# A change to a kernel

A Trainium2 kernel in raw Bass. Each change is traced through the code before it is run; then its result is given, and at the end why.

## The inputs

The reference program's inputs, by name, type and shape:

~~~text
L0_attn_x: float32 [32, 256, 128]
L0_attn_wq: float32 [128, 1024]
L0_attn_wk_down: float32 [128, 64]
L0_attn_wv_down: float32 [128, 64]
L0_attn_wk_up: float32 [32, 128]
L0_attn_wv_up: float32 [32, 128]
L0_attn_wo: float32 [1024, 128]
L0_ffn_switch_w: float32 [128, 8]
L0_ffn_switch_b: float32 [8]
L0_ffn_w1: float32 [8, 128, 512]
L0_ffn_b1: float32 [8, 512]
L0_ffn_w2: float32 [8, 512, 128]
L0_ffn_b2: float32 [8, 128]
L1_attn_w_qkv: float32 [384, 128]
L1_attn_w_out: float32 [128, 128]
L1_attn_b_out: float32 [128]
L1_ffn_w_gate: int32 [384, 128]
L1_ffn_w_up: int32 [384, 128]
L1_ffn_w_down: int32 [128, 384]
L2_attn_ln_gamma: float32 [128]
L2_attn_ln_beta: float32 [128]
L2_attn_W_in: float32 [128, 512]
L2_attn_b_in: float32 [512]
L2_attn_conv_w: float32 [256, 3]
L2_attn_conv_b: float32 [256]
L2_attn_W_delta: float32 [256, 256]
L2_attn_b_delta: float32 [256]
L2_attn_W_out: float32 [256, 128]
L2_attn_b_out: float32 [128]
L2_ffn_W1: float32 [8, 512, 128]
L2_ffn_b1: float32 [8, 512]
L2_ffn_W2: float32 [8, 128, 512]
L2_ffn_b2: float32 [8, 128]
L3_attn_w_in: float32 [256, 128]
L3_attn_b_in: float32 [256]
L3_attn_w_a: float32 [128, 1, 32]
L3_attn_b_a: float32 [128]
L3_attn_w_b: float32 [128, 1, 32]
L3_attn_b_b: float32 [128]
L3_attn_w_out: float32 [128, 256]
L3_attn_b_out: float32 [128]
L3_ffn_wqkv: float32 [2, 128, 1536]
L3_ffn_q_scale: float32 [2, 64]
L3_ffn_k_scale: float32 [2, 64]
L3_ffn_wo: float32 [2, 512, 128]
L3_ffn_ln_g: float32 [2, 128]
L3_ffn_ln_b: float32 [2, 128]
L3_ffn_w1: float32 [2, 128, 682]
L3_ffn_b1: float32 [2, 682]
L3_ffn_w2: float32 [2, 341, 128]
L3_ffn_b2: float32 [2, 128]
~~~

## The kernel

This version passes the check below. Parts that the changes do not touch are left out, as marked.

~~~python
from contextlib import ExitStack
import numpy as np
import concourse.bass as bass
from concourse import mybir
F32 = mybir.dt.float32
I32 = mybir.dt.int32
ALU = mybir.AluOpType
ACT = mybir.ActivationFunctionType
AX = mybir.AxisListType
P = 128
B, T = 32, 256
N = B * T
C = 512
ROUNDS = N // (2 * C)
PAIRS = B // 2
# ... lines 16 to 18 left out
HEADS, N_KV, LAT = 8, 2, 32
# ... lines 20 to 22 left out
TAPS3, DEPTH, DH, WINDOW, HID3 = 32, 2, 64, 64, 341
QKV = 3 * HEADS * DH
BLK = 32
class Step:
    def __init__(self, sem, by):
        self.sem, self.by, self.base, self.per = sem, by, by * PRIME, 0
        self.inc = (sem, by)
    def at(self, i, n=0):
# ... lines 31 to 41 stand in the diff
            STEPS[name].per = 0
STEPS = {}
NUMBER = []
COMPUTE = [
    "mean", "centered", "squared", "variance", "deviation", "logged", "scaled", "normed", "copied",
# ... lines 47 to 53 left out
def cols(i, u, width, parts=2):
    return bass.ds(i * (parts * width) + u * width, width)
def build(nc, a, out):
    ctx = ExitStack()
    with ctx:
        def keep(name, shape, dt=F32):
            return ctx.enter_context(nc.sbuf_tensor(name, shape, dt))
        STEPS.clear()
        NUMBER.clear()
        for n in COMPUTE:
            STEPS[n] = Step(ctx.enter_context(nc.semaphore(n)), 1)
        for n in MOVES:
# ... lines 66 to 72 stand in the diff
            "causal": keep("causal", [P, 2, T]),
            "band": keep("band", [P, 2, T]),
            "eps": keep("eps", [P, 1]),
            "half": keep("minus_half", [P, 16]),
        }
        ps = ctx.enter_context(nc.psum_tensor("banks", [P, 8, C], F32))
# ... lines 79 to 97 left out
def on_chip(nc, mem):
    NUMBER.append(len(NUMBER))
    return lambda name, *shape, dt=F32: mem.enter_context(nc.sbuf_tensor(f"{name}_{NUMBER[-1]}", list(shape), dt))
def bank(ps, n, *shape):
    size = int(np.prod(shape))
    v = ps[:, n, 0:size]
    if len(shape) == 1:
        return v
    names = "abc"[:len(shape)]
    return v.rearrange(f"p ({' '.join(names)}) -> p {' '.join(names)}", **dict(zip(names[1:], shape[1:])))
def start(nc, m, a):
    S = STEPS
    with nc.Block() as block:
        @block.sync
        def _(sp):
            for step in S.values():
                sp.sem_inc(step.sem, step.base)
        @block.gpsimd
# ... lines 116 to 121 stand in the diff
            pool.memset(m["band"][:], 0.0).then_inc(S["g1"].sem, 1)
            pool.wait_ge(S["g1"].sem, PRIME + 2)
            pool.affine_select(out=m["ident"][:], in_=m["ident"][:], compare_op=ALU.not_equal, fill=1.0,
                               base=0, pattern=[[-1, P]], channel_multiplier=1)
            for qb in range(2):
                pool.affine_select(out=m["causal"][:, qb, :], in_=m["causal"][:, qb, :], compare_op=ALU.is_ge,
                                   fill=NEG, base=qb * P, pattern=[[-1, T]], channel_multiplier=1)
                last = pool.affine_select(out=m["band"][:, qb, :], in_=m["band"][:, qb, :], compare_op=ALU.is_ge,
                                          fill=NEG, base=qb * P, pattern=[[-1, T]], channel_multiplier=1)
            last.then_inc(S["g1"].sem, 1)
# ... lines 132 to 137 left out
def load(nc, pairs):
    S = STEPS
    with nc.Block() as block:
        @block.sync
        def _(sp):
            for dst, src in pairs:
                sp.dma_start(dst, src).then_inc(S["loaded"].sem, 16)
            sp.wait_ge(S["loaded"].sem, S["loaded"].base + 16 * len(pairs))
# ... lines 146 to 149 left out
    S = STEPS
# ... lines 151 to 153 left out
        with Stage(R, silu=2, weighed=2, added=2), nc.Block() as block:
# ... lines 155 to 159 left out
                        act.wait_ge(S["first"].sem, PRIME)
# ... lines 161 to 171 left out
                        sp.wait_ge(S["first"].sem, PRIME)
# ... lines 173 to 175 left out
    S = STEPS
# ... lines 177 to 181 left out
def layer_norm(nc, ps, m, src, dst, affine=None, shifted=False):
    S, W = STEPS, 4
    R = N // (W * C)
    with ExitStack() as mem:
        buf = on_chip(nc, mem)
        xc, sq, sd = buf("ln_xc", P, W, C), buf("ln_sq", P, W, C), buf("ln_sd", P, W, C)
# ... lines 188 to 195 left out
        with Stage(R, mean=W, centered=W, squared=W, variance=W, logged=W, deviation=W, scaled=W, normed=W,
# ... lines 197 to 200 left out
                    pool.memset(hs[:], 0.0).then_inc(S["first"].sem, 1)
                    pool.wait_ge(S["first"].sem, S["first"].base + 1)
# ... lines 203 to 220 left out
            def _(act):
                act.preload_act_table_set("natural_log_exp_and_others")
                with act.Fori(0, R) as i:
                    for u in range(W):
                        act.wait_ge(*S["centered"].at(i, u))
                        act.wait_ge(*S["variance"].at(i, u - W))
                        act.activation(sq[:, u], xc[:, u], ACT.Square).then_inc(*S["squared"].inc)
                    for u in range(W):
# ... lines 229 to 233 left out
                        act.activation(sd[:, u], sd[:, u], ACT.Exp, scale=-0.5).then_inc(*S["deviation"].inc)
            @block.vector
            def _(dve):
                with dve.Fori(0, R) as i:
                    for u in range(W):
                        dve.wait_ge(*S["mean"].at(i, u))
                        dve.wait_ge(*S["normed"].at(i, u - W))
                        if shifted:
                            dve.wait_ge(*S["copied"].at(i, u))
                        dve.tensor_tensor(xc[:, u], source(i, u), ps[:, u, :], ALU.subtract)\
                            .then_inc(*S["centered"].inc)
                    for u in range(W):
                        dve.wait_ge(*S["deviation"].at(i, u))
                        if affine:
                            dve.tensor_tensor(xc[:, u], xc[:, u], sd[:, u], ALU.mult).then_inc(*S["scaled"].inc)
                            dve.wait_ge(*S["scaled"].at(i, u))
                            dve.tensor_scalar(dst[:, cols(i, u, C, W)], xc[:, u], gb[:, 0:1], gb[:, 1:2], ALU.mult,
                                              ALU.add).then_inc(*S["normed"].inc)
                        else:
                            dve.tensor_tensor(dst[:, cols(i, u, C, W)], xc[:, u], sd[:, u], ALU.mult)\
                                .then_inc(*S["normed"].inc)
        skip(affine is None, R, "scaled", W)
        skip(not shifted, R, "copied", W)
        if shifted:
            S["first"].base += 1
# ... lines 259 to 278 stand in the diff
        self.ps, self.m, self.mask, self.scale, self.dv, self.k_tile, self.v_at = ps, m, mask, scale, dv, k_tile, v_at
# ... lines 280 to 289 stand in the diff
        self.o = buf("attended_tok", P, 2, HEADS * dv)
    def pe_step(self, pe, i, t, ready):
        S, ps = STEPS, self.ps
        if t < 16:
            u, qb, par, pp = UNITS[t]
            rows, nk = slice(64 * par, 64 * par + 64), P * (qb + 1)
            if t % 8 == 0:
                for what in ready(i, u):
                    pe.wait_ge(*what)
            pe.wait_ge(*S["masked"].at(i, t - 2))
            for a, tile, head in heads_of(pp, par):
# ... lines 301 to 307 stand in the diff
            pe.wait_ge(*S["turned_sb"].at(i, n - 2))
# ... lines 309 to 317 stand in the diff
            if n % 4 == 0:
                pe.wait_ge(*S["attended"].at(i, n // 4 - 2))
            for a, tile, head in heads_of(pp, par):
                at = self.v_at(head)
                for kb in range(qb + 1):
                    mm = pe.matmul(ps[:, 4 + qb, head * self.dv:(head + 1) * self.dv],
                                   self.pt[:, n % 2, (2 * a + kb) * P:(2 * a + kb + 1) * P],
                                   self.v[:, u, kb, at:at + self.dv], start=(kb == 0), stop=(kb == qb))
            mm.then_inc(*S["mixed"].inc)
    def act_step(self, act, i, t):
        S, ps = STEPS, self.ps
        if t < 16:
# ... lines 330 to 344 stand in the diff
            act.wait_ge(*S["mixed"].at(i, n - 2))
            nk = P * (qb + 1)
            act.activation(self.pt[:, n % 2].rearrange("p (a k) -> p a k", a=2)[:, :, 0:nk],
# ... lines 348 to 354 stand in the diff
            dve.reciprocal(self.rs[:, u, qb], self.sums[:, u, qb]).then_inc(*S["rowsum"].inc)
            dve.wait_ge(*S["rowsum"].at(i, n // 4))
            dve.wait_ge(*S["projected"].at(*self.o_read(i, n // 4)))
            dve.tensor_tensor(self.o[:, qb].rearrange("p (h d) -> p h d", h=HEADS),
# ... lines 359 to 375 stand in the diff
    with ExitStack() as mem:
        buf = on_chip(nc, mem)
        wqt, wkut, wvut, wo = buf("wqt", P, HEADS, P), buf("wkut", P, LAT), buf("wvut", P, LAT), buf("wo0", P, HEADS, P)
        wkd, wvd = buf("wkd", P, N_KV * LAT), buf("wvd", P, N_KV * LAT)
        wq, wk, wv = buf("wq_lat", P, HEADS, 64), buf("wk_lat", P, N_KV, 2, 64), buf("wo_lat", P, 2, P)
        xf, ot = buf("xf", P, 2, T), buf("ot", P, 2, 2, T)
        core = Core(nc, ps, m, mem, m["causal"], float(P) ** -0.5, LAT, lambda tile: tile // 2,
# ... lines 383 to 386 left out
        with Stage(1, prep=1, prep_sb=2), nc.Block() as block:
# ... lines 388 to 396 left out
            def _(dve):
                dve.memset(wq[:], 0.0)
                dve.memset(wk[:], 0.0).then_inc(*S["prep_sb"].inc)
                dve.wait_ge(*S["prep_sb"].at(0, 0))
                dve.wait_ge(*S["prep"].at(0, 0))
                dve.tensor_copy(wq[:, :, 0:LAT], bank(ps, 0, HEADS, LAT))
                dve.tensor_copy(wv[:], bank(ps, 1, 2, P))
# ... lines 404 to 451 stand in the diff
                last = dve.tensor_copy(core.kt[:, u].rearrange("p a t -> p (a t)"), src)
            elif k == 3:
                last = dve.tensor_copy(core.v[:, u].rearrange("p a t -> p (a t)"), src[:, 0:P])
            elif k == 4:
                last = dve.tensor_copy(ot[:, u].rearrange("p a t -> p (a t)"), src)
# ... lines 457 to 499 stand in the diff
    with ExitStack() as mem:
        buf = on_chip(nc, mem)
        w1, w2 = buf("w1e", P, EXPERTS, FF0), buf("w2e", P, EXPERTS, FT, P)
        b1, b2 = buf("b1e", P, EXPERTS, FT), buf("b2e", EXPERTS, P)
# ... lines 504 to 507 left out
        xf, lg, ex, r1 = buf("xf", P, 2, C), buf("lg", P, 2, 4, 8), buf("ex", P, 2, 4, 8), buf("r1", P, 2, 4, 4)
# ... lines 509 to 515 left out
        with Stage(R, copied=2, projected=2, prep=2, prep_sb=2, v1=2, v2=2, v3=2, v4=2, v5=2, v6=2, v7=2, v8=2,
# ... lines 517 to 519 left out
            def _(pool):
                pool.iota(rank_i[:], pattern=[[-1, EXPERTS]], base=EXPERTS, channel_multiplier=0)
                pool.memset(pick[:], 0.0).then_inc(S["g5"].sem, 1)
                pool.wait_ge(S["g5"].sem, S["g5"].base + 1)
# ... lines 524 to 526 left out
                with pool.Fori(0, R) as i:
                    for u in range(2):
                        pool.wait_ge(*S["m3"].at(i, HID * (u + 1) - 1 - 2 * HID))
                        pool.wait_ge(S["first"].sem, PRIME)
                        pool.tensor_copy(xf[:, u], m["xn"][:, cols(i, u, C)]).then_inc(*S["copied"].inc)
            @block.tensor
            def _(pe):
                pe.wait_ge(S["g5"].sem, S["g5"].base + 2)
# ... lines 535 to 635 left out
    S = STEPS
    with ExitStack() as mem:
        buf = on_chip(nc, mem)
        wq, wout, bout, blocks = buf("wqkv1", P, 3 * P), buf("wout1", P, P), buf("bout1", P, 1), buf("blocks", P, P)
        xf, ks, kx, kp = buf("xf", P, 2, T), buf("k_min", P, 2, 2, P), buf("k_exp", P, 2, 2, P), buf("k_phi", P, 2, 2, P)
        va = buf("v_one", P, 2, 2, P + 1)
        qs, qx, qp = buf("q_min", P, 2, T), buf("q_exp", P, 2, T), buf("q_phi", P, 2, T)
        kv, kd = buf("kv_heads", P, 2, P), buf("k_heads", P, 2, P)
        z, y = buf("z_inv", P, 2, T), buf("y1", P, 2, T)
        load(nc, [(wq[:], a["L1_attn_w_qkv"]), (wout[:], a["L1_attn_w_out"]), (bout[:], column(a["L1_attn_b_out"]))])
        with Stage(PAIRS, copied=2, projected=2, m1=2, m2=2, m3=2, m4=2, v1=2, v2=2, v3=2, v4=2, v5=2, v6=2, v7=2,
                   v8=2, a1=2, a2=2, a3=2, a4=2), nc.Block() as block:
# ... lines 648 to 663 left out
                        pool.wait_ge(S["first"].sem, PRIME)
                        pool.tensor_copy(xf[:, u], m["xn"][:, cols(i, u, T)]).then_inc(*S["copied"].inc)
# ... lines 666 to 712 left out
                        act.wait_ge(S["first"].sem, PRIME)
# ... lines 714 to 722 left out
                        dve.tensor_scalar(ks[:, u], k_ps, 0.0, None, ALU.min).then_inc(*S["v1"].inc)
# ... lines 724 to 751 left out
def integer_ffn(nc, ps, m, a):
    S, R = STEPS, ROUNDS
    FT = HID1 // P
    with ExitStack() as mem:
        buf = on_chip(nc, mem)
        raw = buf("raw", P, 3, HID1, dt=I32)
# ... lines 758 to 762 left out
        with Stage(R, up=2 * FT, act_a=2 * FT, gated=2 * FT, m1=2 * FT, silu=2, weighed=2, added=2), nc.Block() as block:
# ... lines 764 to 810 left out
    S, R = STEPS, ROUNDS
    IT = INNER // P
    with ExitStack() as mem:
        buf = on_chip(nc, mem)
# ... lines 815 to 932 left out
    S = STEPS
# ... lines 934 to 936 left out
        buf = on_chip(nc, mem)
# ... lines 938 to 941 left out
        with Stage(R, fetched0=4, fetched1=4, m1=2, v1=2, m2=4, silu=4, weighed=4, added=4), nc.Block() as block:
# ... lines 943 to 954 left out
                            sp.wait_ge(S["first"].sem, PRIME)
# ... lines 956 to 990 left out
                        dve.tensor_copy(wc[:, u], ps[:, u, 0:P]).then_inc(*S["v1"].inc)
# ... lines 992 to 998 left out
def conv_mixer(nc, ps, m, a):
    S = STEPS
    SEQS, K = 8, T // BLK
    R = B // SEQS
    SETS, CS = 4, 8
    with ExitStack() as mem:
        buf = on_chip(nc, mem)
# ... lines 1006 to 1022 left out
        W = 3 * BLK
# ... lines 1024 to 1032 left out
        with Stage(R, m1=8, a1=8, v1=8, m2=8, v2=8, a2=4, v3=4, v4=8, m3=4, a3=4), nc.Block() as block:
# ... lines 1034 to 1070 left out
                        act.wait_ge(S["first"].sem, PRIME)
# ... lines 1072 to 1074 left out
            def _(dve):
                with dve.Fori(0, R) as i:
                    for z in range(8):
                        dve.wait_ge(*S["a1"].at(i, z))
                        seqs = zt[:, z % 2, :, z // 2 * 2:z // 2 * 2 + 2, 1:K + 1]
                        dve.transpose(seqs.rearrange("p c b k -> p b k c"),
                                      zb[:, z % 2].rearrange("p (b k t) -> p b k t", b=2, k=K)[:, :, :, ::-1])\
                            .then_inc(*S["v1"].inc)
                    for g in range(SETS):
                        for q in range(2):
# ... lines 1085 to 1087 left out
                            dve.tensor_tensor(cc[:, g % 2, q].rearrange("p (c n) -> p c n", c=CS),
                                              bank(ps, 2 + n % 4, CS, SEQS * K),
                                              bt[:, q, g * CS:(g + 1) * CS].unsqueeze(2)
                                              .to_broadcast([P, CS, SEQS * K]), ALU.add).then_inc(*S["v2"].inc)
                        dve.wait_ge(*S["a2"].at(i, g))
                        for q in range(2):
                            last = dve.tensor_tensor(zt[:, q, g * CS:(g + 1) * CS, :, 1:K + 1],
# ... lines 1095 to 1097 left out
                        last.then_inc(*S["v3"].inc)
# ... lines 1099 to 1105 left out
def local_attention(nc, ps, m, a, layer):
    S = STEPS
    QW = HEADS * DH
    with ExitStack() as mem:
        buf = on_chip(nc, mem)
        wqkv, wo = buf("wqkv3", P, QKV), buf("wo3", P, 4, P)
        rope, tab, qks = buf("rope", P, 2, 4, DH), buf("rope_scaled", P, 2, 4, DH), buf("qk_scale", P, 2, DH)
        hf, qk, sq = buf("hf", P, 2, 1, T), buf("qk_raw", P, 2, 2 * QW), buf("qk_sq", P, 2 * QW)
        st, tw, ot = buf("qk_rot", P, 2, 2 * QW), buf("qk_cross", P, 2, 2 * QW), buf("ot", P, 4, T)
        ss, rn = buf("sumsq", P, 2, 16), buf("rnorm", P, 2, 16)
        core = Core(nc, ps, m, mem, m["band"], 8.0, DH, lambda tile: tile, lambda head: head * DH)
# ... lines 1117 to 1127 stand in the diff
        def freed(i, n):
            x = order[n]
            name, mine = ("freed_act", by_act) if x in by_act else ("freed_dve", by_dve)
            return S[name].at(i, mine.index(x) - (len(mine) if n < 0 else 0))
        core.o_read = lambda i, w: (i, at["ot", w - 2] if w >= 2 else at["ot", w + 2] - len(order))
        def pe_event(pe, i, x):
            kind, r = x
            e = at[x]
            o = ps[:, 6 + e % 2]
# ... lines 1137 to 1148 stand in the diff
            elif kind == "ot":
                pe.wait_ge(*S["attended"].at(i, r))
# ... lines 1151 to 1157 stand in the diff
        def dve_event(dve, i, x):
            kind, r = x
            src = ps[:, 6 + at[x] % 2]
# ... lines 1161 to 1167 stand in the diff
                last = dve.tensor_copy(ot[:, :, r % 2 * P:(r % 2 + 1) * P], bank(ps, 6 + at[x] % 2, 4, P))
            else:
# ... lines 1170 to 1184 stand in the diff
                pool.memset(hf[:], 0.0).then_inc(S["g5"].sem, 1)
                for tb in range(2):
                    for w in range(2):
                        pool.tensor_tensor(tab[:, tb, 2 * w], rope[:, tb, 2 * w], qks[:, w], ALU.mult)
                        last = pool.tensor_tensor(
                            tab[:, tb, 2 * w + 1].rearrange("p (a d) -> p a d", a=2),
                            rope[:, tb, 2 * w + 1].rearrange("p (a d) -> p a d", a=2),
# ... lines 1192 to 1287 stand in the diff
    FT = 3
    with ExitStack() as mem:
        buf = on_chip(nc, mem)
        w1, w2, b1, b2 = buf("w1t", P, 2, FT, P), buf("w2t", P, FT, P), buf("b1t", P, 2, FT), buf("b2t", P, 1)
        gg, hd = buf("gelu_g", P, 2, C), buf("hid3", P, 2, C)
        load(nc, [(w1[:], a["L3_ffn_w1"][layer]), (w2[:], a["L3_ffn_w2"][layer].rearrange("(f p) d -> p f d", p=P)),
                  (b1[:], a["L3_ffn_b1"][layer]), (b2[:], column(a["L3_ffn_b2"][layer]))])
        with Stage(R, up=2 * FT, act_a=2 * FT, gated=2 * FT, m1=2 * FT, added=2), nc.Block() as block:
# ... lines 1296 to 1315 left out
            def _(act):
                with act.Fori(0, R) as i:
                    for h in range(2 * FT):
                        act.wait_ge(*S["up"].at(i, h))
                        act.wait_ge(*S["gated"].at(i, h - 2))
                        act.activation(gg[:, h % 2], ps[:, 2 * (h % 2) + 1, :], ACT.Gelu,
                                       bias=b1[:, 1, h % FT:h % FT + 1]).then_inc(*S["act_a"].inc)
# ... lines 1323 to 1336 left out
    half = np.arange(0, DH, 2, dtype=np.float32)
    t = np.arange(T, dtype=np.float32)
    freqs = t[:, None] * (1.0 / 10000.0 ** (half / DH))[None, :].astype(np.float32)
    base = (half + 0.4 * DH) / (1.4 * DH)
    scale = base[None, :] ** ((t - T // 2) / float(WINDOW // 2))[:, None]
    freqs, scale = np.concatenate([freqs, freqs], -1), np.concatenate([scale, scale], -1)
# ... lines 1343 to 1380 left out
~~~

## The check

Each version is built for the chip and then run in the instruction-level simulator with its race detector on. The run must end, and the outputs must be finite and agree with the reference within bounds. A version can fail by a data race, a semaphore race, a deadlock, NaN or inf, wrong values, a read of memory that it has not written, or a refusal by the build. The simulator fills memory that was never written with NaN and refuses most reads of bytes that still belong to an earlier tile.

## Change 1, to the kernel above

~~~diff
--- before.py
+++ after.py
@@ -31,11 +31,12 @@
         first = self.base + (n + 1) * self.by
         return (self.sem, i * (self.per * self.by) + first)
 class Stage:
-    def __init__(self, rounds, **per):
-        self.rounds, self.per = rounds, per
+    def __init__(self, rounds, early=(), **per):
+        self.rounds, self.early, self.per = rounds, early, per
     def __enter__(self):
         for name, per in self.per.items():
             STEPS[name].per = per
+            STEPS[name].base += (name in self.early) * per * STEPS[name].by
     def __exit__(self, *_):
         for name, per in self.per.items():
             STEPS[name].base += self.rounds * per * STEPS[name].by
@@ -66,7 +67,7 @@
             STEPS[n] = Step(ctx.enter_context(nc.semaphore(n)), 16)
         m = {
             "x": keep("x_res", [P, N]),
-            "xn": keep("xn", [P, N]),
+            "xn": keep("xn", [P, N + T]),
             "s": keep("s_branch", [P, N]),
             "ident": keep("ident", [P, P]),
             "mean": keep("mean_matrix", [P, P]),
@@ -116,6 +117,7 @@
         def _(pool):
             pool.memset(m["ident"][:], 0.0).then_inc(S["g1"].sem, 1)
             pool.memset(m["mean"][:], 1.0 / P)
+            pool.memset(m["xn"][:, N:], 0.0)
             pool.memset(m["eps"][:], EPS)
             pool.memset(m["half"][:], -0.5)
             pool.memset(m["causal"][:], 0.0)
@@ -259,20 +261,35 @@
 def skip(unused, rounds, name, per):
     if unused:
         STEPS[name].base -= rounds * per * STEPS[name].by
-def shift_in(pool, dst, src, i, u, width, free, parts=2):
+def shift_in(pool, dst, src, i, u, width, free, parts=2, first=None):
     S = STEPS
     seqs = width // T
     pool.wait_ge(*free)
     pool.wait_ge(S["first"].sem, PRIME)
     for b in range(seqs):
-        at = i * (parts * width) + u * width + b * T
+        at = (i * (parts * width) + u * width if first is None else first) + b * T
         pool.tensor_copy(dst[0:64, b, :], src[0:64, bass.ds(at, T)])
         last = pool.tensor_copy(dst[64:128, b, 1:T], src[64:128, bass.ds(at, T - 1)])
     last.then_inc(*S["copied"].inc)
 UNITS = [(u, qb, par, pp) for u in range(2) for qb in range(2) for par in range(2) for pp in range(2)]
-TAIL = 6
+TURN, MIX = 2, 3
+STEPS_T = 22
 def heads_of(pp, par):
     return [(a, 2 * pp + a, 2 * (2 * pp + a) + par) for a in range(2)]
+def pass_over(eng, name, n, count):
+    if count:
+        eng.wait_ge(*STEPS[name].at(-1, n - 1))
+        eng.sem_inc(STEPS[name].sem, count)
+def first_ones(eng, name, events, made, make, first=0):
+    skipped = 0
+    for n, x in enumerate(events):
+        if made(x):
+            pass_over(eng, name, first + n - skipped, skipped)
+            skipped = 0
+            make(x)
+        else:
+            skipped += 1
+    pass_over(eng, name, first + len(events) - skipped, skipped)
 class Core:
     def __init__(self, nc, ps, m, mem, mask, scale, dv, k_tile, v_at):
         buf = on_chip(nc, mem)
@@ -280,10 +297,9 @@
         self.tiles = 4 if dv == DH else 2
         self.qt = buf("qt", P, 2, 4, T)
         self.kt = buf("kt", P, 2, self.tiles, T)
-        self.v = buf("v_tok", P, 2, 2, self.tiles * 2 * DH if dv == DH else N_KV * LAT)
-        self.sm = buf("masked_scores", P, 2, 2, T)
-        self.pr = buf("probs", P, 2, 2, T)
-        self.nm = buf("minus_max", P, 2, 2)
+        self.v = buf("v_tok", P, 2, 2, HEADS * DH if dv == DH else N_KV * LAT)
+        self.pr = buf("probs", P, 4, 2, T)
+        self.nm = buf("minus_max", P, 4, 2)
         self.pt = buf("probs_t", P, 2, C)
         self.sums = buf("row_sums", P, 2, 2, HEADS)
         self.rs = buf("inv_sums", P, 2, 2, HEADS)
@@ -301,7 +317,7 @@
                 mm = pe.matmul(ps[:, t % 2, a * T:a * T + nk], self.qt[rows, u, tile, qb * P:(qb + 1) * P],
                                self.kt[rows, u, self.k_tile(tile), 0:nk], start=True, stop=True)
             mm.then_inc(*S["scores"].inc)
-        n = t - 1
+        n = t - TURN
         if 0 <= n < 16:
             u, qb, par, pp = UNITS[n]
             pe.wait_ge(*S["exps"].at(i, n))
@@ -309,9 +325,9 @@
             for a in range(2):
                 for kb in range(qb + 1):
                     mm = pe.transpose(ps[:, 2 + n % 2, (2 * a + kb) * P:(2 * a + kb + 1) * P],
-                                      self.pr[:, n % 2, a, kb * P:(kb + 1) * P], self.m["ident"][:])
+                                      self.pr[:, n % 4, a, kb * P:(kb + 1) * P], self.m["ident"][:])
             mm.then_inc(*S["turned"].inc)
-        n = t - 2
+        n = t - MIX
         if 0 <= n < 16:
             u, qb, par, pp = UNITS[n]
             pe.wait_ge(*S["turned_sb"].at(i, n))
@@ -330,15 +346,14 @@
             u, qb, par, pp = UNITS[t]
             nk = P * (qb + 1)
             act.wait_ge(*S["rowmax"].at(i, t))
-            act.wait_ge(*S["turned"].at(i, t - 2))
             if t % 4 == 0:
                 act.wait_ge(*S["attended"].at(i, t // 4 - 4))
             for a, tile, head in heads_of(pp, par):
-                last = act.activation(self.pr[:, t % 2, a, 0:nk], self.sm[:, t % 2, a, 0:nk], ACT.Exp,
-                                      bias=self.nm[:, t % 2, a:a + 1],
+                scores = self.pr[:, t % 4, a, 0:nk]
+                last = act.activation(scores, scores, ACT.Exp, bias=self.nm[:, t % 4, a:a + 1],
                                       accum_out=self.sums[:, u, qb, head:head + 1])
             last.then_inc(*S["exps"].inc)
-        n = t - 1
+        n = t - TURN
         if 0 <= n < 16:
             qb = UNITS[n][1]
             act.wait_ge(*S["turned"].at(i, n))
@@ -348,7 +363,18 @@
                            bank(ps, 2 + n % 2, 2, T)[:, :, 0:nk], ACT.Copy).then_inc(*S["turned_sb"].inc)
     def dve_step(self, dve, i, t):
         S, ps = STEPS, self.ps
-        n = t - 3
+        if t < 16:
+            u, qb, par, pp = UNITS[t]
+            nk = P * (qb + 1)
+            dve.wait_ge(*S["scores"].at(i, t))
+            dve.wait_ge(*S["turned"].at(i, t - 4))
+            dve.scalar_tensor_tensor(self.pr[:, t % 4, :, 0:nk], bank(ps, t % 2, 2, T)[:, :, 0:nk], self.scale,
+                                     self.mask[:, qb:qb + 1, 0:nk].to_broadcast([P, 2, nk]), ALU.mult, ALU.add)\
+                .then_inc(*S["masked"].inc)
+            dve.wait_ge(*S["masked"].at(i, t))
+            dve.tensor_reduce(self.nm[:, t % 4, :], self.pr[:, t % 4, :, 0:nk], AX.X, ALU.max, negate=True)\
+                .then_inc(*S["rowmax"].inc)
+        n = t - MIX - 1
         if 0 <= n < 16 and n % 4 == 3:
             u, qb = UNITS[n][0:2]
             dve.wait_ge(*S["mixed"].at(i, n))
@@ -359,17 +385,6 @@
                               bank(ps, 4 + qb, HEADS, self.dv),
                               self.rs[:, u, qb].unsqueeze(2).to_broadcast([P, HEADS, self.dv]), ALU.mult)\
                 .then_inc(*S["attended"].inc)
-        if t < 16:
-            u, qb, par, pp = UNITS[t]
-            nk = P * (qb + 1)
-            dve.wait_ge(*S["scores"].at(i, t))
-            dve.wait_ge(*S["exps"].at(i, t - 2))
-            dve.scalar_tensor_tensor(self.sm[:, t % 2, :, 0:nk], bank(ps, t % 2, 2, T)[:, :, 0:nk], self.scale,
-                                     self.mask[:, qb:qb + 1, 0:nk].to_broadcast([P, 2, nk]), ALU.mult, ALU.add)\
-                .then_inc(*S["masked"].inc)
-            dve.wait_ge(*S["masked"].at(i, t))
-            dve.tensor_reduce(self.nm[:, t % 2, :], self.sm[:, t % 2, :, 0:nk], AX.X, ALU.max, negate=True)\
-                .then_inc(*S["rowmax"].inc)
 CORE = dict(scores=16, masked=16, rowmax=16, exps=16, turned=16, turned_sb=16, mixed=16, rowsum=4, attended=4)
 def latent_attention(nc, ps, m, a):
     S = STEPS
@@ -404,48 +419,57 @@
                 for half in range(2):
                     last = dve.tensor_copy(wk[:, :, half, 0:LAT], wkd[:].rearrange("p (k l) -> p k l", k=N_KV))
                 last.then_inc(*S["prep_sb"].inc)
-        order = [(u, k) for u in range(2) for k in range(4)] + [(u, k) for u in range(2) for k in (4, 5)]
+        when = {t: [] for t in range(STEPS_T)}
+        for k in range(4):
+            when[2 + k].append((1, k))
+            when[10 + k].append((0, k))
+        for u in range(2):
+            when[8 * u + 12].append((u, 4))
+            when[8 * u + 13].append((u, 5))
+        order = [x for t in range(STEPS_T) for x in when[t]]
         at = {x: n for n, x in enumerate(order)}
-        core.o_read = lambda i, w: (i, at[0, 4] if w >= 2 else at[1, 4] - 12)
-        def event(k):
-            return k % 2 + 6
-        def pe_part(pe, i, u, k):
-            e = at[u, k]
+        PER = len(order)
+        core.o_read = lambda i, w: (i, at[0, 4] if w >= 2 else at[1, 4] - PER)
+        early = lambda x: x[0] == 0 and x[1] < 4
+        def pe_part(pe, i, x):
+            u, k = x
+            e = at[x]
+            o = ps[:, 6 + e % 2]
             pe.wait_ge(*S["freed_dve"].at(i, e - 2))
             if k < 2:
                 if k == 0:
-                    pe.wait_ge(*S["copied"].at(i, u))
+                    pe.wait_ge(*S["copied"].at(i, 1 - u))
                 for tile in range(2):
-                    mm = pe.matmul(ps[:, event(e), tile * T:(tile + 1) * T],
+                    mm = pe.matmul(o[:, tile * T:(tile + 1) * T],
                                    wq[:, 2 * (2 * k + tile):2 * (2 * k + tile) + 2].rearrange("p h l -> p (h l)"),
                                    xf[:, u], start=True, stop=True)
             elif k == 2:
                 for kv in range(N_KV):
-                    mm = pe.matmul(ps[:, event(e), kv * T:(kv + 1) * T], wk[:, kv].rearrange("p h l -> p (h l)"),
+                    mm = pe.matmul(o[:, kv * T:(kv + 1) * T], wk[:, kv].rearrange("p h l -> p (h l)"),
                                    xf[:, u], start=True, stop=True)
             elif k == 3:
                 for tb in range(2):
-                    mm = pe.matmul(ps[:, event(e), tb * 64:(tb + 1) * 64], xf[:, u, tb * P:(tb + 1) * P], wvd[:],
+                    mm = pe.matmul(o[:, tb * 64:(tb + 1) * 64], xf[:, u, tb * P:(tb + 1) * P], wvd[:],
                                    start=True, stop=True)
             elif k == 4:
                 pe.wait_ge(*S["attended"].at(i, 2 * u + 1))
                 for c in range(2):
                     for qb in range(2):
-                        mm = pe.transpose(ps[:, event(e), (2 * c + qb) * P:(2 * c + qb + 1) * P],
+                        mm = pe.transpose(o[:, (2 * c + qb) * P:(2 * c + qb + 1) * P],
                                           core.o[:, qb, c * P:(c + 1) * P], m["ident"][:])
             else:
-                pe.wait_ge(*S["freed_dve"].at(i, e - 1))
+                pe.wait_ge(*S["freed_dve"].at(i, at[u, 4]))
                 for c in range(2):
-                    mm = pe.matmul(ps[:, event(e), 0:T], wv[:, c], ot[:, u, c], start=(c == 0), stop=(c == 1))
+                    mm = pe.matmul(o[:, 0:T], wv[:, c], ot[:, u, c], start=(c == 0), stop=(c == 1))
             mm.then_inc(*S["projected"].inc)
-        def dve_part(dve, i, u, k):
-            e = at[u, k]
-            dve.wait_ge(*S["projected"].at(i, e))
+        def dve_part(dve, i, x):
+            u, k = x
+            dve.wait_ge(*S["projected"].at(i, at[x]))
             if k == 0:
-                dve.wait_ge(*S["scores"].at(i, 8 * u - 9))
+                dve.wait_ge(*S["scores"].at(i, -1 if u else 7))
             if k == 3:
-                dve.wait_ge(*S["mixed"].at(i, 8 * u - 9))
-            src = ps[:, event(e)]
+                dve.wait_ge(*S["mixed"].at(i, -1 if u else 7))
+            src = ps[:, 6 + at[x] % 2]
             if k < 2:
                 last = dve.tensor_copy(core.qt[:, u, 2 * k:2 * k + 2].rearrange("p a t -> p (a t)"), src)
             elif k == 2:
@@ -457,43 +481,39 @@
             else:
                 last = dve.tensor_copy(m["s"][:, cols(i, u, T)], src[:, 0:T])
             last.then_inc(*S["freed_dve"].inc)
-        with Stage(PAIRS, copied=2, projected=12, freed_dve=12, **CORE), nc.Block() as block:
+        with Stage(PAIRS, ["copied", "projected", "freed_dve"], copied=2, projected=PER, freed_dve=PER, **CORE), \
+                nc.Block() as block:
             @block.gpsimd
             def _(pool):
+                pass_over(pool, "copied", 0, 1)
+                pool.tensor_copy(xf[:, 0], m["xn"][:, 0:T]).then_inc(*S["copied"].inc)
                 with pool.Fori(0, PAIRS) as i:
-                    for u in range(2):
-                        pool.wait_ge(*S["projected"].at(i, at[u, 3] - 12))
+                    for u in (1, 0):
+                        pool.wait_ge(*S["projected"].at(i, at[u, 3] - PER))
                         pool.wait_ge(S["first"].sem, PRIME)
-                        pool.tensor_copy(xf[:, u], m["xn"][:, cols(i, u, T)]).then_inc(*S["copied"].inc)
+                        at_u = bass.ds(i * (2 * T) + (T if u else 2 * T), T)
+                        pool.tensor_copy(xf[:, u], m["xn"][:, at_u]).then_inc(*S["copied"].inc)
             @block.tensor
             def _(pe):
+                first_ones(pe, "projected", order, early, lambda x: pe_part(pe, -1, x))
                 with pe.Fori(0, PAIRS) as i:
-                    for u in range(2):
-                        for k in range(4):
-                            pe_part(pe, i, u, k)
-                    for t in range(16 + TAIL):
-                        core.pe_step(pe, i, t, lambda i, u: [S["freed_dve"].at(i, at[u, 3])])
-                        if t in (8 + TAIL - 2, 16 + TAIL - 2):
-                            pe_part(pe, i, t // 16, 4)
-                        if t in (8 + TAIL - 1, 16 + TAIL - 1):
-                            pe_part(pe, i, t // 16, 5)
+                    for t in range(STEPS_T):
+                        core.pe_step(pe, i, t, lambda i, u: [S["freed_dve"].at(i, at[u, 3] - (0 if u else PER))])
+                        for x in when[t]:
+                            pe_part(pe, i, x)
             @block.scalar
             def _(act):
                 with act.Fori(0, PAIRS) as i:
-                    for t in range(17):
+                    for t in range(STEPS_T):
                         core.act_step(act, i, t)
             @block.vector
             def _(dve):
+                first_ones(dve, "freed_dve", order, early, lambda x: dve_part(dve, -1, x))
                 with dve.Fori(0, PAIRS) as i:
-                    for u in range(2):
-                        for k in range(4):
-                            dve_part(dve, i, u, k)
-                    for t in range(16 + TAIL):
+                    for t in range(STEPS_T):
                         core.dve_step(dve, i, t)
-                        if t in (8 + TAIL - 2, 16 + TAIL - 2):
-                            dve_part(dve, i, t // 16, 4)
-                        if t in (8 + TAIL - 1, 16 + TAIL - 1):
-                            dve_part(dve, i, t // 16, 5)
+                        for x in when[t]:
+                            dve_part(dve, i, x)
 def experts(nc, ps, m, a):
     S, R = STEPS, ROUNDS
     FT = FF0 // P
@@ -1117,11 +1137,22 @@
         load(nc, [(wqkv[:], a["L3_ffn_wqkv"][layer]), (wo[:], a["L3_ffn_wo"][layer].rearrange("(c p) o -> p c o", p=P)),
                   (rope[:], a["rope"]), (qks[:, 0], a["L3_ffn_q_scale"][layer].partition_broadcast(P)),
                   (qks[:, 1], a["L3_ffn_k_scale"][layer].partition_broadcast(P))])
-        order = []
-        for step in (0, 1, "t0", 2, "t1", 3, "t2", "t3"):
-            order += [(x, step) for x in "qkv"] if isinstance(step, int) else [(x, int(step[1])) for x in ("qt", "kt")]
+        when = {t: [] for t in range(STEPS_T)}
+        for first, r in ((0, 2), (10, 0)):
+            when[first] += [("q", r), ("k", r)]
+            when[first + 1] += [("v", r), ("q", r + 1)]
+            when[first + 2] += [("k", r + 1), ("v", r + 1)]
+            when[first + 5] += [("qt", r), ("kt", r)]
+            when[first + 7] += [("qt", r + 1), ("kt", r + 1)]
+        for w in range(4):
+            when[4 * w + 8].append(("ot", w))
         for u in range(2):
-            order += [("ot", 2 * u), ("ot", 2 * u + 1), ("out", u)]
+            when[8 * u + 13].append(("out", u))
+        pos = {2: 0, 3: 1, 0: 2, 1: 3}
+        NORMS = {first + 2 * (r % 2) + 1: r for first, rr in ((0, 2), (10, 0)) for r in (rr, rr + 1)}
+        ROTATE = {t + 1: r for t, r in NORMS.items()}
+        order = [x for t in range(STEPS_T) for x in when[t]]
+        early = lambda x: x[0] in ("q", "k", "v", "qt", "kt") and x[1] < 2
         at = {x: n for n, x in enumerate(order)}
         by_act = [x for x in order if x[0] in ("q", "k", "v")]
         by_dve = [x for x in order if x not in by_act]
@@ -1137,12 +1168,12 @@
             pe.wait_ge(*freed(i, e - 2))
             if kind in ("q", "k", "v"):
                 if kind == "q" and r % 2 == 0:
-                    pe.wait_ge(*S["copied"].at(i, r // 2))
+                    pe.wait_ge(*S["copied"].at(i, 1 - r // 2))
                 w = "qkv".index(kind) * QW
                 mm = pe.matmul(o, hf[:, r // 2, 0, r % 2 * P:(r % 2 + 1) * P], wqkv[:, w:w + QW], start=True, stop=True)
             elif kind in ("qt", "kt"):
                 if kind == "qt":
-                    pe.wait_ge(*S["unit"].at(i, r))
+                    pe.wait_ge(*S["unit"].at(i, pos[r]))
                 for c in range(4):
                     first = (kind == "kt") * QW + c * P
                     mm = pe.transpose(o[:, c * P:(c + 1) * P], st[:, r % 2, first:first + P], m["ident"][:])
@@ -1151,7 +1182,7 @@
                 for c in range(4):
                     mm = pe.transpose(o[:, c * P:(c + 1) * P], core.o[:, r % 2, c * P:(c + 1) * P], m["ident"][:])
             else:
-                pe.wait_ge(*freed(i, e - 1))
+                pe.wait_ge(*freed(i, at["ot", 2 * r + 1]))
                 for c in range(4):
                     mm = pe.matmul(o[:, 0:T], wo[:, c], ot[:, c], start=(c == 0), stop=(c == 3))
             mm.then_inc(*S["projected"].inc)
@@ -1161,7 +1192,7 @@
             dve.wait_ge(*S["projected"].at(i, at[x]))
             if kind in ("qt", "kt"):
                 if kind == "qt" and r % 2 == 0:
-                    dve.wait_ge(*S["scores"].at(i, 8 * (r // 2) - 9))
+                    dve.wait_ge(*S["scores"].at(i, -1 if r else 7))
                 dst = core.qt if kind == "qt" else core.kt
                 last = dve.tensor_copy(dst[:, r // 2, :, r % 2 * P:(r % 2 + 1) * P], bank(ps, 6 + at[x] % 2, 4, P))
             elif kind == "ot":
@@ -1170,15 +1201,9 @@
                 xn = m["xn"][:, cols(i, r, T)]
                 last = dve.tensor_tensor(xn, xn, src[:, 0:T], ALU.add)
             last.then_inc(*S["freed_dve"].inc)
-        def tails(t):
-            for u in range(2):
-                if t == 8 * u + 8 + TAIL - 3:
-                    yield ("ot", 2 * u)
-                if t == 8 * u + 8 + TAIL - 2:
-                    yield ("ot", 2 * u + 1)
-                if t == 8 * u + 8 + TAIL - 1:
-                    yield ("out", u)
-        with Stage(PAIRS, copied=2, projected=len(order), freed_act=len(by_act), freed_dve=len(by_dve), squared=4,
+        made = ["copied", "projected", "freed_act", "freed_dve", "squared", "sumsq", "rnorm", "v1", "straight",
+                "crossed", "rotated", "unit"]
+        with Stage(PAIRS, made, copied=2, projected=len(order), freed_act=len(by_act), freed_dve=len(by_dve), squared=4,
                    sumsq=4, rnorm=4, v1=4, straight=4, crossed=4, rotated=4, unit=4, **CORE), nc.Block() as block:
             @block.gpsimd
             def _(pool):
@@ -1192,96 +1217,122 @@
                             qks[:, w].rearrange("p (a d) -> p a d", a=2)[:, ::-1], ALU.mult)
                 last.then_inc(S["g5"].sem, 1)
                 pool.wait_ge(S["g5"].sem, S["g5"].base + 2)
+                def shift(i, u, first):
+                    pool.wait_ge(*S["unit"].at(i, 2 * (1 - u) - 1))
+                    shift_in(pool, hf[:, u], m["xn"], i, u, T, S["projected"].at(i, at["v", 2 * u + 1] - len(order)),
+                             first=first)
+                    pool.wait_ge(*S["copied"].at(i, 1 - u))
+                def tile(i, r):
+                    p = pos[r]
+                    pool.wait_ge(*S["freed_act"].at(i, by_act.index(("k", r))))
+                    pool.wait_ge(*S["rotated"].at(i, p - 2))
+                    for w in range(2):
+                        raw = qk[:, r % 2, w * QW:(w + 1) * QW].rearrange("p (h a d) -> p h a d", a=2, d=DH // 2)
+                        last = pool.tensor_tensor(
+                            tw[:, r % 2, w * QW:(w + 1) * QW].rearrange("p (h a d) -> p h a d", a=2, d=DH // 2),
+                            raw[:, :, ::-1, :],
+                            tab[:, r % 2, 2 * w + 1].rearrange("p (a d) -> p a d", a=2).unsqueeze(1)
+                            .to_broadcast([P, HEADS, 2, DH // 2]), ALU.mult)
+                    last.then_inc(*S["crossed"].inc)
+                    pool.wait_ge(*S["v1"].at(i, p))
+                    pool.tensor_tensor(rn[:, r % 2], rn[:, r % 2], m["half"][:], ALU.pow).then_inc(*S["rnorm"].inc)
+                    pool.wait_ge(*S["rnorm"].at(i, p))
+                    pool.wait_ge(*S["rotated"].at(i, p))
+                    heads = st[:, r % 2].rearrange("p (h d) -> p h d", d=DH)
+                    pool.tensor_tensor(heads, heads, rn[:, r % 2].unsqueeze(2).to_broadcast([P, 16, DH]),
+                                       ALU.mult).then_inc(*S["unit"].inc)
+                for name in ("crossed", "rnorm", "unit"):
+                    pass_over(pool, name, 0, 2)
+                pass_over(pool, "copied", 0, 1)
+                shift(-1, 0, 0)
+                tile(-1, 0)
+                tile(-1, 1)
                 with pool.Fori(0, PAIRS) as i:
-                    pool.wait_ge(*S["unit"].at(i, -1))
-                    for u in range(2):
-                        shift_in(pool, hf[:, u], m["xn"], i, u, T, S["projected"].at(i, at["v", 2 * u + 1] - len(order)))
-                    pool.wait_ge(*S["copied"].at(i, 1))
-                    for r in range(4):
-                        pool.wait_ge(*S["freed_act"].at(i, 3 * r + 1))
-                        pool.wait_ge(*S["rotated"].at(i, r - 2))
-                        for w in range(2):
-                            raw = qk[:, r % 2, w * QW:(w + 1) * QW].rearrange("p (h a d) -> p h a d", a=2, d=DH // 2)
-                            last = pool.tensor_tensor(
-                                tw[:, r % 2, w * QW:(w + 1) * QW].rearrange("p (h a d) -> p h a d", a=2, d=DH // 2),
-                                raw[:, :, ::-1, :],
-                                tab[:, r % 2, 2 * w + 1].rearrange("p (a d) -> p a d", a=2).unsqueeze(1)
-                                .to_broadcast([P, HEADS, 2, DH // 2]), ALU.mult)
-                        last.then_inc(*S["crossed"].inc)
-                        pool.wait_ge(*S["v1"].at(i, r))
-                        pool.tensor_tensor(rn[:, r % 2], rn[:, r % 2], m["half"][:], ALU.pow)\
-                            .then_inc(*S["rnorm"].inc)
-                        pool.wait_ge(*S["rnorm"].at(i, r))
-                        pool.wait_ge(*S["rotated"].at(i, r))
-                        heads = st[:, r % 2].rearrange("p (h d) -> p h d", d=DH)
-                        pool.tensor_tensor(heads, heads, rn[:, r % 2].unsqueeze(2).to_broadcast([P, 16, DH]),
-                                           ALU.mult).then_inc(*S["unit"].inc)
+                    shift(i, 1, i * (2 * T) + T)
+                    tile(i, 2)
+                    tile(i, 3)
+                    shift(i, 0, i * (2 * T) + 2 * T)
+                    tile(i, 0)
+                    tile(i, 1)
             @block.tensor
             def _(pe):
+                first_ones(pe, "projected", order, early, lambda x: pe_event(pe, -1, x))
                 with pe.Fori(0, PAIRS) as i:
-                    for x in order[:-6]:
-                        pe_event(pe, i, x)
-                    for t in range(16 + TAIL):
-                        core.pe_step(pe, i, t, lambda i, u: [freed(i, at["kt", 2 * u + 1]),
-                                                             S["freed_act"].at(i, 6 * u + 5)])
-                        for x in tails(t):
+                    for t in range(STEPS_T):
+                        core.pe_step(pe, i, t, lambda i, u: [freed(i, at[x, 2 * u + 1] - (0 if u else len(order)))
+                                                             for x in ("kt", "v")])
+                        for x in when[t]:
                             pe_event(pe, i, x)
+            def act_event(act, i, x):
+                kind, r = x
+                p = pos[r]
+                act.wait_ge(*S["projected"].at(i, at[x]))
+                if kind == "q":
+                    act.wait_ge(*S["straight"].at(i, p - 2))
+                    act.wait_ge(*S["crossed"].at(i, p - 2))
+                    act.wait_ge(*S["squared"].at(i, p - 2))
+                if kind == "v":
+                    act.wait_ge(*S["mixed"].at(i, -1 if r > 1 else 7))
+                    dst = core.v[:, r // 2, r % 2]
+                else:
+                    w = "qk".index(kind)
+                    dst = qk[:, r % 2, w * QW:(w + 1) * QW]
+                act.activation(dst, ps[:, 6 + at[x] % 2], ACT.Copy).then_inc(*S["freed_act"].inc)
+                if kind == "k":
+                    act.wait_ge(*S["sumsq"].at(i, p - 1))
+                    act.wait_ge(*S["freed_act"].at(i, by_act.index(x)))
+                    act.activation(sq[:], qk[:, r % 2], ACT.Square).then_inc(*S["squared"].inc)
             @block.scalar
             def _(act):
+                pass_over(act, "squared", 0, 2)
+                first_ones(act, "freed_act", by_act, early, lambda x: act_event(act, -1, x))
                 with act.Fori(0, PAIRS) as i:
-                    for r in range(4):
-                        act.wait_ge(*S["projected"].at(i, at["q", r]))
-                        act.wait_ge(*S["straight"].at(i, r - 2))
-                        act.wait_ge(*S["crossed"].at(i, r - 2))
-                        act.wait_ge(*S["squared"].at(i, r - 2))
-                        for w in range(2):
-                            act.wait_ge(*S["projected"].at(i, at["qk"[w], r]))
-                            act.activation(qk[:, r % 2, w * QW:(w + 1) * QW], ps[:, 6 + at["qk"[w], r] % 2], ACT.Copy)\
-                                .then_inc(*S["freed_act"].inc)
-                        act.wait_ge(*S["projected"].at(i, at["v", r]))
-                        if r % 2 == 0:
-                            act.wait_ge(*S["mixed"].at(i, 8 * (r // 2) - 9))
-                        act.activation(core.v[:, r // 2, r % 2], ps[:, 6 + at["v", r] % 2], ACT.Copy)\
-                            .then_inc(*S["freed_act"].inc)
-                        act.wait_ge(*S["sumsq"].at(i, r - 1))
-                        act.wait_ge(*S["freed_act"].at(i, 3 * r + 1))
-                        act.activation(sq[:], qk[:, r % 2], ACT.Square).then_inc(*S["squared"].inc)
-                    for t in range(17):
+                    for t in range(STEPS_T):
                         core.act_step(act, i, t)
+                        for x in when[t]:
+                            if x in by_act:
+                                act_event(act, i, x)
             def dve_norms(dve, i, r):
-                dve.wait_ge(*S["squared"].at(i, r))
-                dve.wait_ge(*S["unit"].at(i, r - 2))
+                p = pos[r]
+                dve.wait_ge(*S["squared"].at(i, p))
+                dve.wait_ge(*S["unit"].at(i, p - 2))
                 dve.tensor_reduce(ss[:, r % 2], sq[:].rearrange("p (h d) -> p h d", d=DH), AX.X, ALU.add)\
                     .then_inc(*S["sumsq"].inc)
-                dve.wait_ge(*S["sumsq"].at(i, r))
+                dve.wait_ge(*S["sumsq"].at(i, p))
                 dve.tensor_scalar(rn[:, r % 2], ss[:, r % 2], 1e-24, None, ALU.max).then_inc(*S["v1"].inc)
-                dve.wait_ge(*S["projected"].at(i, at["kt", r - 2] if r >= 2 else at["kt", r + 2] - len(order)))
+                dve.wait_ge(*S["projected"].at(i, at["kt", (r + 2) % 4] - (len(order) if r > 1 else 0)))
                 for w in range(2):
                     last = dve.tensor_tensor(st[:, r % 2, w * QW:(w + 1) * QW].rearrange("p (h d) -> p h d", d=DH),
                                              qk[:, r % 2, w * QW:(w + 1) * QW].rearrange("p (h d) -> p h d", d=DH),
                                              tab[:, r % 2, 2 * w:2 * w + 1].to_broadcast([P, HEADS, DH]), ALU.mult)
                 last.then_inc(*S["straight"].inc)
             def dve_rotate(dve, i, r):
-                dve.wait_ge(*S["straight"].at(i, r))
-                dve.wait_ge(*S["crossed"].at(i, r))
+                dve.wait_ge(*S["straight"].at(i, pos[r]))
+                dve.wait_ge(*S["crossed"].at(i, pos[r]))
                 dve.tensor_tensor(st[:, r % 2], st[:, r % 2], tw[:, r % 2], ALU.add).then_inc(*S["rotated"].inc)
             @block.vector
             def _(dve):
                 dve.wait_ge(S["g5"].sem, S["g5"].base + 2)
+                for name in ("sumsq", "v1", "straight", "rotated"):
+                    pass_over(dve, name, 0, 2)
+                for t in range(STEPS_T):
+                    if NORMS.get(t, 2) < 2:
+                        dve_norms(dve, -1, NORMS[t])
+                    if ROTATE.get(t, 2) < 2:
+                        dve_rotate(dve, -1, ROTATE[t])
+                    mine = [x for x in when[t] if x in by_dve]
+                    first_ones(dve, "freed_dve", mine, early, lambda x: dve_event(dve, -1, x),
+                               by_dve.index(mine[0]) if mine else 0)
                 with dve.Fori(0, PAIRS) as i:
-                    for r in range(6):
-                        if r < 4:
-                            dve_norms(dve, i, r)
-                            dve_rotate(dve, i, r)
-                        if r in (1, 2, 3):
-                            dve_event(dve, i, ("qt", r - 1))
-                            dve_event(dve, i, ("kt", r - 1))
-                    for kind in ("qt", "kt"):
-                        dve_event(dve, i, (kind, 3))
-                    for t in range(16 + TAIL):
+                    for t in range(STEPS_T):
                         core.dve_step(dve, i, t)
-                        for x in tails(t):
-                            dve_event(dve, i, x)
+                        if t in NORMS:
+                            dve_norms(dve, i, NORMS[t])
+                        if t in ROTATE:
+                            dve_rotate(dve, i, ROTATE[t])
+                        for x in when[t]:
+                            if x in by_dve:
+                                dve_event(dve, i, x)
         S["g5"].base += 2
 def gelu_ffn(nc, ps, m, a, layer, h_in):
     S, R = STEPS, ROUNDS
~~~

### Trace

1. The hunks, in order.
- Stage takes `early` and raises each named base by `per * by` on entry.
- `xn` grows by T columns, and the pad `[:, N:]` is zeroed by pool.
- `shift_in` takes a start column. `pass_over` and `first_ones` are new.
- Core loses `sm`. `pr` and `nm` get four slots, exp runs in place, lags become TURN=2 and MIX=3, and mask and max move ahead of the attended part.
- Latent attention gets a schedule `when`, a prologue with i=-1, and early `copied`, `projected`, `freed_dve`.
- Local attention gets the same on banks 6 and 7, with twelve early semaphores.

2. Counting. On entry the base becomes old+per, so `at(-1, n)` equals old+n+1. The prologue must therefore make exactly `per` increments. `pass_over` at n waits for the engine's own earlier n, then adds the skipped count. Exit adds `rounds * per`. The total is per + rounds*per, which agrees.

3. Pad. In trip 15 the u=0 source starts at 15*512+512 = 8192 = N and runs to N+T. Is that written? `pool.memset(m["xn"][:, N:], 0.0)` covers it, so the read is defined and in bounds. Pair 16's results are never used.

4. Core slots. DVE writes `pr[t%4]` after `turned.at(i, t - 4)`, so the transposes of the former tile have finished and, before them, its exp. The same wait protects `nm[t%4]`. ACT waits `rowmax(t)` before exp in place. Score bank t%2 is rewritten after `masked(t-2)`, bank 2+n%2 after `turned_sb(n-2)`, and `pt[n%2]` after `mixed(n-2)`. ACT's dropped `turned(t-2)` is carried by DVE's wait. `sm` loses 4 KiB and `pr` gains 4 KiB, so space barely moves.

5. Step order in the core. DVE at t=7 needs mixed(3), made by PE at t=6, which needs turned_sb(3), made by ACT at t=5. PE step 5 needs masked(3) and exps(3), both from steps before. No cycle appears there.

6. Latent order: (1,0..3) are events 0..3, (0,0..2) are 4..6, (0,4) is 7, (0,3) is 8, (0,5) is 9, (1,4) is 10, (1,5) is 11. PER is 12. In the prologue PE adds 4, makes 4, 5, 6, adds 1, makes 8, adds 3, which is 12. Event 8 writes bank 6 and waits `freed_dve.at(-1, 6)`. The former real user of bank 6 is event 6, and DVE is the only reader, so the count covers it. Event 0 of trip 0 waits for DVE index 10, added only after event 8 was copied. `copied.at(-1, 1)` is one pass plus one copy. Here the skipped events lose nothing, since one engine frees both banks in order.

7. Latent steady trips. `q` for u=0 is refilled at t=10 after `scores.at(i, 7)`, `v` at t=13 after mixed(7); u=1 at t=2..5 after the former trip's last. PE reads u=1 at t=8 after event 3 and u=0 after event 8 of the trip before. These close.

8. Local order, run by hand: q2 0, k2 1, v2 2, q3 3, k3 4, v3 5, qt2 6, kt2 7, qt3 8, kt3 9, ot0 10, q0 11, k0 12, v0 13, q1 14, k1 15, v1 16, ot1 17, out0 18, qt0 19, kt0 20, ot2 21, qt1 22, kt1 23, ot3 24, out1 25. Bank is 6+e%2. ACT frees q, k, v; DVE frees the rest. Two engines free these banks, so does the argument of step 6 still hold once 17 and 18 are skipped?

9. Prologue of PE: pass 11, then events 11 to 16, pass 2 for 17 and 18, event 19. q0 waits for kt3 on DVE and k0 for ot0, both passed at t=7 and t=8. v0, q1, k1, v1 wait ACT's q0, k0, v0, q1. The pass over 17 and 18 waits only `projected.at(-1, 16)`, PE's own work.

10. Event 19, qt0, transposes into bank 7. Its former real user is event 15, k1, read by ACT: `act.activation(dst, ps[:, 6 + at[x] % 2], ACT.Copy)`. qt0 waits `freed(i, e - 2)`, which is ot1, the sixth freed_dve count. In a steady trip ot1 itself waited for `freed(15)`, k1's copy. In the prologue ot1 is a bare `sem_inc`, and PE skips that wait.

11. Does the DVE side imply k1's copy? DVE runs norms 0 at t=11, rotate 0 at t=12, then passes ot1 at t=12. Norms 1, which waits for k1's square, come only at t=13. So count six comes before any wait on k1.

12. Does `unit.at(-1, 2)` imply it? `tile(-1, 0)` waits freed_act of k0, v1 and rotated at position 2. Those rest on square 0, which ACT issues before v0, q1 and k1. PE's latest wait on ACT is v1's, on q1, the copy before k1. Nothing orders qt0's write of bank 7 after ACT's read of it.

13. Event 20, kt0, writes bank 6, last used by v1 (event 16). It waits out0, passed after norms 1, so k1's square is done. qt1 (22) and kt1 (23) follow kt0 and qt0, both freed by DVE; kt1 is covered, and qt1 is covered only once kt0 is ordered after ACT's copy of v1.

14. Would it hang first? norms 1 waits unit index 1, passed; k1's square waits sumsq of position 2, from norms 0; tile(-1,1) follows. The prologue ends. In trip 0, event 0 waits freed ot3, passed at t=20. qt2 at t=5 needs rotate 2 at DVE's t=2, which is reachable.

15. Weight. The Trainium skill's PSUM page states that a TensorE write and a ScalarE read of one bank and quadrant must be kept apart by a semaphore, and hardware does not arbitrate. Pool's long tile work probably puts qt0 well after the k1 copy in time, so values would likely survive; yet no wait expresses that order. Earlier stages close. The forecast is a data race in the local attention prologue, on bank 7 between qt0 and k1, with bank 6 between kt0 and v1 next.

Verdict before the run: it fails with a data race (chance of passing: 17 in 100).

### Result

The version failed with a data race.

~~~text
PsumBankConflict: PSUM bank conflict (core 0): PE WRITE(banks) and the earlier Activation READ(banks) both use PSUM bank 7, partitions 0-31, and nothing orders them: the earlier instruction is Activation instruction #1926 and engine PE is only synchronized with Activation instructions through #1925.
Prior Instruction I-6099 : ACT Activation wait:S[projected]>=332 out=[dt.float32@qk_raw_13_set+1536:[[2048, 128], [1, 512]]] in=[dt.float32@banks_set+3584:[[4096, 128], [1, 512]], 0, 1, 0] func=ActivationFunctionType.Copy  update:S[freed_act]++1
Current Instruction I-5609 :  PE Matmult wait:S[unit]>=67 out=[dt.float32@banks_set+3584:[[4096, 128], [1, 128]]] in=[dt.float32@ident_set:[[128, 128], [1, 128]], dt.float32@qk_rot_13_set:[[2048, 128], [1, 128]]] start_tensor_calc=True stop_tensor_calc=True is_transpose=True tile_size=(128, 128) tile_position=(0, 0) 
~~~

## Trying a fix

Steps 10 to 12 found it: I-6099 is k1's Activation copy out of bank 7, I-5609 is qt0's first transpose, and PE's knowledge stops at #1925, the copy before #1926. PE needs its own wait on `freed_act` through v1, which also closes step 13's bank 6 pair.

~~~diff
--- before.py
+++ after.py
@@ -1174,4 +1174,5 @@
             elif kind in ("qt", "kt"):
                 if kind == "qt":
+                    pe.wait_ge(*freed(i, at["v", r | 1]))
                     pe.wait_ge(*S["unit"].at(i, pos[r]))
                 for c in range(4):
~~~

`at["v", 1]` is the last of the twelve `freed_act` counts, so in the prologue PE waits for both k1's and v1's copies before qt0; kt0 follows in PE order. ACT reaches v1 from norms 0 and PE's event 16, neither needing qt0, so no cycle appears. In later trips ot1, out0 and kt2 already imply these copies or wait for them. No count or space changes. A second hidden fault in the long prologue remains the risk. Chance of passing: 84 in 100.

The patched version passed the check.

The run bears out that the added wait clears the reported bank 7 pair in the simulator; the patched version was not run on a chip. This is a cure: PE now waits for the copies themselves. It adds a little order: in the prologue qt0 also waits for v1's copy, which only kt0 needs. In the trips it adds none: before qt0, PE has waited for v1's copy at out0, and before qt2, at step 5, it has waited for `exps` 3, which ACT issues after v3's copy. The prologue and all its early events stay. Step 13's bank 6 pair was never reported, so the pass alone does not prove its repair.

## Why change 1 failed

Where each earlier use of the bank was itself ordered, a wait on the event two places back protects a bank if that event really ran, or if the count that stands for it is added only after the bank's last real user is done, as in step 6. The older kernel ran every event in every trip, so `freed(i, e - 2)` named a real user of the bank, except for the first two events of trip 0, which had none in the stage. The rule that engines on one bank and quadrant need a semaphore comes from the Trainium skill's PSUM page. The order is missing on a chip too; whether the accesses would meet there is timing, which was not run.

The trace in hindsight. The forecast was right, and steps 10 to 12 decided it. Step 13's second pair follows from the code but was not reported. The pass of the patched version, which keeps the rest of the change, supports the closures of steps 3 to 7 and 14 in the simulator. Step 15's "values would likely survive" is a guess that no run tested.

To carry over. When a prologue counts skipped events as done, check each bank wait that names a skipped event: the last event that really used that bank, and the engine that read it, must still be ordered before the new write.
